# A change to a kernel

A Trainium2 kernel in raw Bass. Each change is traced through the code before it is run; then its result is given, and at the end why.

## The inputs

From the reference program:

~~~python
kernel_name = 'mk_gps_d1_gnn_r8_85d112'
~~~

The reference program's inputs, by name, type and shape:

~~~text
x: float32 [1250, 1024]
src: int32 [40000]
dst: int32 [40000]
L0_gnn_rms_w: float32 [1024]
L0_gnn_W_down: float32 [1024, 256]
L0_gnn_Wl: float32 [256, 256]
L0_gnn_Wr: float32 [256, 256]
L0_gnn_att: float32 [4, 64]
L0_gnn_W_up: float32 [256, 1024]
L0_mix_Wq: float32 [1024, 1024]
L0_mix_bq: float32 [1024]
L0_mix_Wk: float32 [1024, 1024]
L0_mix_bk: float32 [1024]
L0_mix_Wv: float32 [1024, 1024]
L0_mix_bv: float32 [1024]
L0_mix_Wo: float32 [1024, 1024]
L0_mix_bo: float32 [1024]
L0_ffn_gate_w: float32 [512, 1024]
L0_ffn_up_w: float32 [512, 1024]
L0_ffn_down_w: float32 [1024, 512]
L0_ffn_s_in: float32 [1]
L0_ffn_s_in_down: float32 [1]
~~~

## The kernel

This version passes the check below. Parts that the changes do not touch are left out, as marked.

~~~python
from contextlib import ExitStack
import concourse.bass as bass
from concourse import mybir
ALU = mybir.AluOpType
ACT = mybir.ActivationFunctionType
AX = mybir.AxisListType
F32 = mybir.dt.float32
I32 = mybir.dt.int32
BF16 = mybir.dt.bfloat16
F32R = mybir.dt.float32r
ds = bass.ds
N, D = 1250, 1024
# ... lines 13 to 16 left out
P = 128
# ... lines 18 to 26 left out
NG = NPAIR // GP
PB = 3
XW = HID + HEADS
PANELS = D // P
TILES = [(0, 418), (418, 416), (834, 416)]
SLOTS = 5
PERJ = 10
NJ = (NG - 1) // PERJ
# ... lines 35 to 39 left out
assert NC * C == N and NJ * PERJ + 1 == NG and NPAIR <= PB * P
# ... lines 41 to 44 left out
        self.eng, self.sem, self.base, self.n = eng, sem, 0, 0
    def mark(self, ins):
        self.n += 1
        ins.then_inc(self.sem, 1)
        return self.base + self.n
    def wait(self, value=None):
        self.eng.wait_ge(self.sem, self.base + self.n if value is None else value)
    def do(self, ins):
        self.mark(ins)
        self.wait()
def allocate(nc, ctx):
    k = Tensors()
    def sb(name, shape, dt=F32):
        return ctx.enter_context(nc.sbuf_tensor(name, shape, dt))
# ... lines 59 to 99 left out
    k.w_max = sb("w_max", [P, NJ, 3])
    k.w_scale = sb("w_scale", [P, 4, 3])
    k.bias_qkv = sb("bias_qkv", [P, 3, KC])
    k.part_iota = sb("part_iota", [P, 1])
    k.w_tile = k.score[:, :, :].rearrange("p (a i) h -> p a (i h)", a=3)
# ... lines 105 to 107 left out
def prepare(nc, a, k):
# ... lines 109 to 112 left out
    with ExitStack() as ctx:
        def S(name, shape, dt=F32):
# ... lines 115 to 117 left out
        def sem(name, ctx=ctx):
            return ctx.enter_context(nc.semaphore(name))
# ... lines 120 to 155 left out
        o.first = k.parts[0:C, 2 * N:3 * N]
        o.hit = k.parts[0:C, 3 * N:4 * N]
        o.before = S("before", [C, C])
# ... lines 159 to 238 left out
        with nc.Block() as block:
            @block.sync
            def _(sp):
                dst1 = a["dst"].rearrange("(a e) -> a e", a=1)
                sp.dma_start(o.dst_i[:, :], a["dst"].rearrange("(p t) -> p t", p=C)).then_inc(s_dsti, 16)
                sp.dma_start(o.next_i[0:C - 1, :], a["dst"][1:E - EC + 1].rearrange("(p t) -> p t", t=EC)).then_inc(s_dsti, 16)
                sp.dma_start(o.next_i[C - 1:C, 0:EC - 1], dst1[:, E - EC + 1:E]).then_inc(s_dsti, 16)
                sp.dma_start(o.next_i[C - 1:C, EC - 1:EC], dst1[:, E - 1:E]).then_inc(s_dsti, 16)
                sp.dma_start(o.src_i[:, :], a["src"].rearrange("(p t) -> p t", p=C)).then_inc(s_src, 16)
                for lst, name in ((src_list, "src"), (dst_list, "dst")):
                    flat = lst.rearrange("r t -> (r t)")
                    sp.dma_start(flat[0:E].rearrange("(p t) -> p t", p=C), a[name].rearrange("(p t) -> p t", p=C)).then_inc(s_list, 16)
                for c in range(XB):
                    sp.dma_start(x_rows[:, c, :], a["x"][C * c:C * c + C, :]).then_inc(s_x[c], 16)
                sp.dma_start(wd[:, :, :], a["L0_gnn_W_down"].rearrange("(k p) n -> p k n", p=P)).then_inc(s_w, 16)
                sp.dma_start(wlr[:, :, 0:HID], a["L0_gnn_Wl"].rearrange("(k p) n -> p k n", p=P)).then_inc(s_w, 16)
                sp.dma_start(wlr[:, :, HID:], a["L0_gnn_Wr"].rearrange("(k p) n -> p k n", p=P)).then_inc(s_w, 16)
                sp.dma_start(rms_col[:, :], a["L0_gnn_rms_w"].rearrange("(k p) -> p k", p=P), allow_slow_non_contiguous=True).then_inc(s_w, 16)
                sp.dma_start(att06[:, :], a["L0_gnn_att"].rearrange("(a h) d -> a (h d)", a=1).to_broadcast([P, HID])).then_inc(s_w, 16)
                for i, name in enumerate(("L0_mix_bq", "L0_mix_bk", "L0_mix_bv")):
                    sp.dma_start(bias_qkv[:, i, :], a[name].rearrange("(k p) -> p k", p=P), allow_slow_non_contiguous=True).then_inc(s_w, 16)
                sp.wait_ge(s_pad, 2)
                for i, lst in enumerate((src_list, dst_list)):
                    flat = lst.rearrange("(a r) t -> a (r t)", a=1)
                    sp.dma_start(flat[:, E:ROWS * TE].rearrange("a (n w) -> a n w", w=PAD),
                                 pad_i[:, i:i + 1, :].to_broadcast([1, (ROWS * TE - E) // PAD, PAD])).then_inc(s_list, 16)
            @block.gpsimd
            def _(pool):
# ... lines 267 to 271 left out
                with pool.If(pool.value_load(o.unsorted[0:1, 0:1]) > 0):
# ... lines 273 to 281 left out
                    with pool.Fori(0, EC) as t:
# ... lines 283 to 286 left out
                        pool.nop().then_inc(s_tick0, 1)
                        for i, lst in enumerate((src_list, dst_list)):
                            nc.gpsimd.indirect_dma_start(
                                out=lst.rearrange("r (t a) -> (r t) a", a=1),
                                out_offset=bass.IndirectOffsetOnAxis(ap=o.pos_now[:, 0:1], axis=0),
                                in_=o.val_now[:, i:i + 1], in_offset=None).then_inc(s_scat, 16)
                        pool.wait_ge(s_scat, 32 * t + 32)
            @block.tensor
            def _(pe):
                pe.wait_ge(s_ocon, 1)
                pe.wait_ge(s_bad, 1)
                pe.matmul(ps_c[:, 0:1], o.one_c[:, :], o.bad[:, :], start=True, stop=True).then_inc(s_sum, 1)
                pe.wait_ge(s_flag, 1)
                with pe.If(pe.value_load(o.unsorted[0:1, 0:1]) > 0):
                    pe.wait_ge(s_ocon, 4)
                    pe.wait_ge(s_hist, 1)
                    for bank, lhs in enumerate((o.before, o.one_c)):
                        for i, (lo, width) in enumerate(TILES):
                            m = pe.matmul(o_ps[bank][i][:, 0:width], lhs[:, 0:C], o.count[:, lo:lo + width], start=True, stop=True)
                    m.then_inc(s_base, 1)
            @block.vector
            def _(v):
# ... lines 309 to 313 left out
                v.tensor_reduce(o.bad[:, :], scratch[:, :], AX.X, ALU.add).then_inc(s_bad, 1)
# ... lines 315 to 321 left out
                with v.If(v.value_load(o.unsorted[0:1, 0:1]) > 0):
# ... lines 323 to 336 left out
                    q.do(v.tensor_tensor_scan(o.first, o.base, o.hit, 0.0, ALU.add, ALU.add))
                    q.do(v.tensor_tensor(o.first, o.first, o.base, ALU.subtract))
                    for i, (lo, width) in enumerate(TILES):
                        q.mark(v.tensor_tensor(o.base[:, lo:lo + width], o.first[:, lo:lo + width], o_ps[0][i][:, 0:width], ALU.add))
                    q.wait()
                    start = q.base + q.n
                    with v.Fori(0, EC) as t:
# ... lines 344 to 346 left out
                        q.do(v.tensor_reduce(o.pos_f[:, ds(t, 1)], o.hit, AX.X, ALU.add))
# ... lines 348 to 350 left out
        with nc.Block() as block:
            @block.sync
            def _(sp):
                for c in range(XB, NC):
                    sp.wait_ge(s_tr, c - XB + 1)
                    sp.dma_start(x_rows[:, c % XB, :], a["x"][C * c:C * c + C, :]).then_inc(s_x[c], 16)
                sp.wait_ge(s_tile, 2)
                sp.dma_start(chunk_list.rearrange("b p -> p b"), chunk_i[:, :], allow_slow_non_contiguous=True).then_inc(s_crow, 16)
                sp.wait_ge(s_crow, 16)
                sp.dma_start(chunk_row[:, :], chunk_list.rearrange("(a b) p -> a (b p)", a=1)).then_inc(s_crow, 16)
                sp.wait_ge(s_local, 1)
                sp.dma_start(local_rows.rearrange("(b p) t -> p b t", b=PB), local_b[:, :, :]).then_inc(s_crow, 16)
                for c in range(NC):
                    sp.wait_ge(s_rowx, c + 1)
                    sp.dma_start(xl_rows[C * c:C * c + C, :], xl_keep[:, c, :]).then_inc(s_store[c % 2], 16)
                sp.wait_ge(s_crow, 48)
                sp.wait_ge(s_list, 64)
                sp.wait_ge(s_src, 16)
                for i in range(2):
                    sp.wait_ge(s_store[i], 16 * (NC // 2))
            @block.gpsimd
            def _(pool):
                g = Steps(pool, s_g)
                g.do(nc.gpsimd.memset(ident[:, :], 0.0))
                g.do(nc.gpsimd.affine_select(out=ident[:, :], in_=ident[:, :], compare_op=ALU.not_equal, fill=1.0,
                                             base=0, pattern=[[-1, P]], channel_multiplier=1))
                nc.gpsimd.tensor_copy(ident_b[:, :], ident[:, :]).then_inc(s_const, 1)
                nc.gpsimd.memset(ones[:, :], 1.0).then_inc(s_const, 1)
                nc.gpsimd.iota(pair_iota[:, :], pattern=[[P, PB]], base=0, channel_multiplier=1,
                               allow_small_or_imprecise_dtypes=True).then_inc(s_const, 1)
                nc.gpsimd.iota(part_iota[:, :], pattern=[[1, 1]], base=0, channel_multiplier=1,
                               allow_small_or_imprecise_dtypes=True).then_inc(s_const, 1)
                nc.gpsimd.iota(nine[:, :], pattern=[[1, NC - 1]], base=1, channel_multiplier=0,
                               allow_small_or_imprecise_dtypes=True).then_inc(s_const, 1)
                nc.gpsimd.memset(kv[:, :, :], 0.0).then_inc(s_const, 1)
                pool.wait_ge(s_tile, 1)
                pool.wait_ge(s_list, 64)
                for b in range(PB):
                    for rows, lst in ((rows_d, dst_list), (rows_s, src_list)):
                        nc.gpsimd.indirect_dma_start(
                            out=rows[:, b, :], out_offset=None, in_=lst,
                            in_offset=bass.IndirectOffsetOnAxis(ap=tile_i[:, b:b + 1], axis=0)).then_inc(s_rows, 16)
                for c in range(NC):
                    pool.wait_ge(s_hi, c + 1)
                    nc.gpsimd.tensor_tensor(xr_parts[:, c, 1, :], xr[:, c % 2, :], xr_parts[:, c, 0, :].bitcast(F32),
                                            ALU.subtract).then_inc(s_parts, 1)
            @block.tensor
            def _(pe):
# ... lines 399 to 448 left out
            @block.scalar
            def _(act):
# ... lines 451 to 492 left out
            @block.vector
            def _(v):
# ... lines 495 to 510 left out
                def statistics(half):
                    cs = slice(half * XB, half * XB + XB)
                    def inv_root(i, dst):
                        v.sem_inc(s_sq, 1)
                        v.wait_ge(s_root, 2 * half + i + 1)
                        q.do(v.reciprocal(sm[:, 4, cs], sm[:, 2 * i + 1, cs]))
# ... lines 517 to 547 left out
                def tables(c):
# ... lines 549 to 552 left out
                    q.mark(v.tensor_reduce(xl_keep[:, c, HID:XW], prod[:, :].rearrange("p (a b) -> p a b", b=DH), AX.X, ALU.add))
# ... lines 554 to 556 left out
                    q.do(v.tensor_reduce(zred[:, :], zsum[:, :].rearrange("p (a b) -> p a b", b=DH), AX.X, ALU.add))
# ... lines 558 to 596 left out
                    if c == XB:
                        pair_lists()
                v.wait_ge(s_lt, 1)
                q.mark(v.tensor_copy(src_idx[:, :], ps_t[:, 0, 0, 0:PB * P]))
                q.do(v.tensor_copy(dst_local[:, :], ps_t[:, 1, 0, 0:PB * P]))
def weight_rows(a):
    return [a["L0_ffn_gate_w"].rearrange("o (b i) -> (o b) i", b=2),
            a["L0_ffn_up_w"].rearrange("o (b i) -> (o b) i", b=2),
            a["L0_ffn_down_w"]]
def score(nc, a, k):
# ... lines 607 to 613 stand in the diff
    ROLE_K, ROLE_V, ROLE_Q = 0, 1, 2
    ITEMS = [(j, role) for j in range(PANELS) for role in (ROLE_K, ROLE_V, ROLE_Q)]
    NI, NTILE = len(ITEMS), 3 * len(ITEMS)
    GU = NG - 2
    UNITS = [KC * NTILE * g // GU for g in range(GU)] + [KC * NTILE] * 3
    GS, LB = 5, 2
    def group_of(unit):
        return max(g for g in range(GU) if UNITS[g] <= unit)
    DONE = [group_of(KC * t + KC - 1) for t in range(NTILE)]
    FIRST = [group_of(KC * t) for t in range(NTILE)]
    tiles_of = lambda role: [t for t in range(NTILE) if ITEMS[t // 3][1] == role]
    K_TILES, V_TILES, Q_TILES = (tiles_of(r) for r in (ROLE_K, ROLE_V, ROLE_Q))
    E_TILES = sorted(K_TILES + Q_TILES)
# ... lines 627 to 636 left out
    t_index = {(what, j, i): n for n, (_, what, j, i) in enumerate(T_PLAN)}
    LAST_G = max(g for g, *_ in T_PLAN) + 2
    with ExitStack() as ctx:
        def sb(name, shape, dt=F32):
            return ctx.enter_context(nc.sbuf_tensor("score_" + name, shape, dt))
        def ps(name, shape):
            return ctx.enter_context(nc.psum_tensor("score_" + name, shape, F32))
        def sem(name):
            return ctx.enter_context(nc.semaphore("score_" + name))
        gath = sb("gath", [P, GS, GP, XW])
        zb = sb("zb", [P, 2, GP * HID])
        neg_iota = sb("neg_iota", [C, 1])
        e16 = sb("e16", [P, GP * HEADS])
        local_bc = sb("local_bc", [C, 2, LB, GP * TE], BF16)
        mask_t = sb("mask_t", [C, 2, GP * TE], F32R)
        w_raw = sb("w_raw", [P, KC, P])
        w_hi = sb("w_hi", [P, 2, KC, P], F32R)
        w_lo = sb("w_lo", [P, 2, KC, P], F32R)
        e_tile = sb("e_tile", [P, TILES[0][1]])
        k_t = sb("k_t", [P, N])
        v_t = sb("v_t", [P, N])
# ... lines 658 to 664 stand in the diff
        s_gath = k.s_gath
        s_kept = [sem(f"s_kept{i}") for i in range(GS)]
        s_loc = [sem(f"s_loc{i}") for i in range(2)]
        s_mt = sem("s_mt")
        s_dist = sem("s_dist")
        s_xr = sem("s_xr")
        s_z = sem("s_z")
        s_abs = sem("s_abs")
        s_sc = sem("s_sc")
        s_raw = sem("s_raw")
        s_whi = sem("s_whi")
        s_wlo = sem("s_wlo")
        s_mix = sem("s_mix")
        s_out = sem("s_out")
        s_phi = sem("s_phi")
# ... lines 680 to 687 stand in the diff
            @block.sync
            def _(sp):
                sp.sem_clear(k.old_sems)
                def local(b):
                    if b >= 2:
                        sp.wait_ge(s_mt, LB * (b - 1))
                    groups = min(LB, NG - LB * b)
                    sp.dma_start(local_bc[:, b % 2, 0:groups, :].rearrange("p g t -> p (g t)"),
                                 local_flat[:, LB * b * GP * TE:(LB * b + groups) * GP * TE].to_broadcast([C, groups * GP * TE])
                                 ).then_inc(s_loc[b % 2], 16)
                def keep(g):
                    sp.wait_ge(s_gath[g % GS], 64 * (g // GS + 1))
                    sp.dma_start(k.edge_rows[g, :, :], gath[:, g % GS, :, :].rearrange("p q d -> p (q d)")).then_inc(s_kept[g % GS], 16)
                def load_weights(i):
                    j, role = ITEMS[i]
# ... lines 703 to 712 stand in the diff
                    sp.wait_ge(s_phi, E_TILES.index(t) + 1)
                    sp.dma_start(k.phi_rows[j, :, lo:lo + width], q_tile[:, n % 3, 0:width]).then_inc(s_qkept[n % 3], 16)
# ... lines 715 to 721 stand in the diff
                    if g < NG:
                        keep(g)
# ... lines 724 to 732 stand in the diff
                sp.wait_ge(s_raw, 16 * NI)
                for i in range(3):
                    sp.wait_ge(s_qkept[i], 16 * PANELS)
                for i in range(GS):
                    sp.wait_ge(s_kept[i], 16 * len(range(i, NG, GS)))
            @block.gpsimd
            def _(pool):
                nc.gpsimd.tensor_scalar(neg_iota[:, :], k.part_iota[0:C, :], -1.0, None, ALU.mult).then_inc(s_init, 1)
                for g in range(NG):
                    if g >= GS:
                        pool.wait_ge(s_sc, g - GS + 1)
                        pool.wait_ge(s_kept[g % GS], 16 * (g // GS))
                    for q in range(GP):
                        nc.gpsimd.indirect_dma_start(
                            out=gath[:, g % GS, q, :], out_offset=None, in_=xl_rows,
                            in_offset=bass.IndirectOffsetOnAxis(ap=src_idx[:, g * GP + q:g * GP + q + 1], axis=0)
                        ).then_inc(s_gath[g % GS], 16)
            @block.tensor
            def _(pe):
                chunk_regs = [[pe.alloc_register(f"score_chunk{i}_{q}") for q in range(GP)] for i in range(2)]
# ... lines 753 to 768 left out
                def panel_units(first, last):
                    for m in range(first, last):
# ... lines 771 to 819 left out
            @block.scalar
            def _(act):
# ... lines 822 to 889 left out
            @block.vector
            def _(v):
# ... lines 892 to 900 left out
                def reduce(g):
                    z = zb[:, g % 2, :].rearrange("p (q d) -> p q d", q=GP)
                    v.wait_ge(s_abs, g + 1)
                    own.do(v.tensor_tensor(z, z, att_b[:, :].unsqueeze(1).to_broadcast([P, GP, HID]), ALU.mult))
                    own.do(v.tensor_reduce(e16[:, :], zb[:, g % 2, :].rearrange("p (a d) -> p a d", d=DH), AX.X, ALU.add))
                    v.tensor_tensor(k.score[:, g * GP:(g + 1) * GP, :], e16[:, :].rearrange("p (q h) -> p q h", q=GP),
                                    gath[:, g % GS, :, HID:XW], ALU.add).then_inc(s_sc, 1)
                def phi(t):
                    lo, width = TILES[t % 3]
                    dst = k_t[:, lo:lo + width] if t in K_TILES else q_tile[:, Q_TILES.index(t) % 3, 0:width]
                    v.wait_ge(s_out, t + 1)
                    v.scalar_tensor_tensor(out=dst, in0=e_tile[:, 0:width], scalar=1.0, in1=dst, op0=ALU.min, op1=ALU.add).then_inc(s_phi, 1)
# ... lines 913 to 922 stand in the diff
                    if g + 1 < NG:
                        add(g + 1)
                    for t in E_TILES:
                        if g == DONE[t] + 1:
                            phi(t)
                    if g < NG:
                        reduce(g)
# ... lines 930 to 938 stand in the diff
    with ExitStack() as ctx:
        def sb(name, shape, dt=F32):
            return ctx.enter_context(nc.sbuf_tensor("max_" + name, shape, dt))
        def ps(name, shape):
            return ctx.enter_context(nc.psum_tensor("max_" + name, shape, F32))
# ... lines 944 to 949 stand in the diff
        pen_f = sb("pen_f", [P, PB, HEADS, TE])
        pen_b = sb("pen_b", [P, PB, HEADS, TE])
        same = sb("same", [P, PB, TE - 1])
        ends = sb("ends", [P, PB, 4, HEADS])
        rows = sb("rows", [HEADS, 4, PB * P])
        on = sb("on", [HEADS, 3, PB * P])
        cond = sb("cond", [HEADS, 6, PB * P])
        back = sb("back", [P, 3, PB, HEADS])
        edge_pen = sb("edge_pen", [P, 2, PB, TE])
        last_t = sb("last_t", [P, PB, TE])
        last = sb("last", [P, PB * P])
        diff = sb("diff", [P, PB * P, HEADS])
        top_last = sb("top_last", [P, PB * P, HEADS])
        ps_a = ps("ps_a", [P, PB, W])
# ... lines 964 to 969 stand in the diff
        s_v = sem("s_v")
        s_ends = sem("s_ends")
        s_on = sem("s_on")
        s_m = sem("s_m")
        s_diff = sem("s_diff")
        s_exp = sem("s_exp")
# ... lines 976 to 986 stand in the diff
                nc.gpsimd.tensor_tensor(k.ext[:, :, 9 + HEADS:9 + 2 * HEADS], top_last[:, 0:NPAIR, :],
                                        k.ext[:, :, HEADS:2 * HEADS].bitcast(F32), ALU.subtract)
            @block.tensor
            def _(pe):
                pe.wait_ge(s_pad, 1)
                for b in range(PB):
                    for h in range(HEADS):
                        t = pe.transpose(ps_a[:, b, h * TE:(h + 1) * TE], k.score[:, b * P:(b + 1) * P, h], k.ident[:, :])
                t.then_inc(s_tr, 1)
                pe.wait_ge(s_ends, 1)
                for b in range(PB):
                    for i in range(4):
                        t = pe.transpose(ps_r[0:HEADS, i, b * P:(b + 1) * P], ends[:, b, i, :], k.ident[:, :])
                t.then_inc(s_tr, 1)
                pe.wait_ge(s_on, 1)
                for i in range(3):
                    for b in range(PB):
                        t = pe.transpose(ps_l[:, (i * PB + b) * HEADS:(i * PB + b + 1) * HEADS],
                                         on[:, i, b * P:(b + 1) * P], k.ident[0:HEADS, 0:HEADS])
                t.then_inc(s_tr, 1)
                pe.wait_ge(s_m, 1)
                for b in range(PB):
                    for h in range(HEADS):
                        lo = (b * HEADS + h) * TE
                        pe.transpose(ps_a[:, b, h * TE:(h + 1) * TE], top[:, lo:lo + TE], k.ident[:, :])
                    t = pe.transpose(ps_r[:, 0, b * P:(b + 1) * P], last_t[:, b, :], k.ident[:, :])
                t.then_inc(s_tr, 1)
            @block.scalar
            def _(act):
                act.wait_ge(s_tr, 1)
                act.activation(flat(peak_t[:, :, :]), flat(ps_a[:, :, :]), ACT.Copy).then_inc(s_cp, 1)
                act.wait_ge(s_tr, 2)
                act.activation(rows[:, :, :], ps_r[0:HEADS, :, 0:PB * P], ACT.Copy).then_inc(s_cp, 1)
                act.wait_ge(s_tr, 3)
                act.activation(back[:, :, :, :].rearrange("p a b c -> p (a b c)"), ps_l[:, 0:3 * PB * HEADS], ACT.Copy).then_inc(s_cp, 1)
                act.wait_ge(s_tr, 4)
                act.activation(last[:, :], ps_r[:, 0, 0:PB * P], ACT.Copy).then_inc(s_cp, 1)
                act.wait_ge(s_diff, 1)
                act.activation(k.prob[:, :, :], diff[:, :, :], ACT.Exp).then_inc(s_prob, 1)
                act.wait_ge(s_prob, 1)
                act.activation(k.ext[:, :, 0:HEADS], k.prob[:, 0:NPAIR, :], ACT.Copy).then_inc(s_exp, 1)
                act.activation(k.ext[:, :, HEADS:2 * HEADS], top_last[:, 0:NPAIR, :], ACT.Copy).then_inc(s_exp, 1)
                act.wait_ge(s_exp, 2)
# ... lines 1030 to 1036 stand in the diff
                    s3 = same[:, b, :].unsqueeze(1).to_broadcast([P, HEADS, TE - 1])
                    q.mark(v.tensor_scalar(pen_f[:, b, :, 1:], s3, BIG, BIG, ALU.mult, ALU.subtract))
                    q.mark(v.tensor_scalar(pen_b[:, b, :, 0:TE - 1], s3, BIG, BIG, ALU.mult, ALU.subtract))
                q.mark(v.memset(pen_f[:, :, :, 0:1], -BIG))
                q.mark(v.memset(pen_b[:, :, :, TE - 1:TE], -BIG))
                q.mark(v.tensor_scalar(last_t[:, :, 0:TE - 1], same[:, :, :], -1.0, 1.0, ALU.mult, ALU.add))
                for i, end in ((0, 0), (1, TE - 1)):
                    q.mark(v.tensor_tensor(edge_pen[:, i, :, :], key[:, :, :], key[:, :, end:end + 1].to_broadcast([P, PB, TE]),
                                           ALU.is_equal))
                    q.mark(v.tensor_copy(ends[:, :, 2 + i, :], key[:, :, end:end + 1].to_broadcast([P, PB, HEADS])))
                q.wait()
                q.mark(v.tensor_scalar(edge_pen[:, :, :, :].rearrange("p a b c -> p (a b c)"),
                                       edge_pen[:, :, :, :].rearrange("p a b c -> p (a b c)"), BIG, BIG, ALU.mult, ALU.subtract))
                v.wait_ge(s_cp, 1)
                q.do(v.tensor_tensor_scan(fwd[:, :], pen_f[:, :, :, :].rearrange("p a b c -> p (a b c)"), flat(peak_t[:, :, :]),
                                          -BIG, ALU.add, ALU.max))
                q.do(v.tensor_tensor_scan(top[:, ::-1], pen_b[:, :, :, :].rearrange("p a b c -> p (a b c)")[:, ::-1], fwd[:, ::-1],
                                          -BIG, ALU.add, ALU.max))
                top4 = top[:, :].rearrange("p (b h e) -> p b h e", b=PB, h=HEADS)
                for b in range(PB):
                    q.mark(v.tensor_copy(ends[:, b, 0, :], top4[:, b, :, TE - 1]))
# ... lines 1058 to 1063 stand in the diff
                q.mark(v.memset(on[:, 2, R - 1:R], 0.0))
                q.mark(v.memset(cond[:, 2:4, 0:1], -BIG))
                q.mark(v.memset(cond[:, 4:6, R - 1:R], -BIG))
                q.mark(v.tensor_tensor(on[:, 2, 0:R - 1], last_key[:, 0:R - 1], first_key[:, 1:R], ALU.is_equal))
                q.do(v.tensor_tensor(cond[:, 0, :], first_key, last_key, ALU.is_equal))
                goes, one = on[:, 2, 0:R - 1], cond[:, 0, :]
                q.do(v.tensor_tensor(cond[:, 2, 1:R], goes, one[:, 0:R - 1], ALU.mult))
                q.do(v.tensor_tensor(cond[:, 4, 0:R - 1], goes, one[:, 1:R], ALU.mult))
                q.do(v.tensor_scalar(cond[:, 2, 1:R], cond[:, 2, 1:R], BIG, BIG, ALU.mult, ALU.subtract))
                q.do(v.tensor_scalar(cond[:, 4, 0:R - 1], cond[:, 4, 0:R - 1], BIG, BIG, ALU.mult, ALU.subtract))
                q.do(v.tensor_scalar(cond[:, 1, 0:R - 1], goes, BIG, BIG, ALU.mult, ALU.subtract))
# ... lines 1075 to 1077 left out
                q.do(v.tensor_tensor_scan(on[:, 1, ::-1], cond[:, 4, ::-1], cond[:, 5, ::-1], -BIG, ALU.add, ALU.max))
                v.sem_inc(s_on, 1)
                v.wait_ge(s_cp, 3)
                for i in range(2):
                    for b in range(PB):
                        for h in range(HEADS):
                            q.mark(v.scalar_tensor_tensor(out=top4[:, b, h, :], in0=edge_pen[:, i, b, :],
                                                          scalar=back[:, i, b, h:h + 1], in1=top4[:, b, h, :],
                                                          op0=ALU.add, op1=ALU.max))
                    q.wait()
                q.do(v.tensor_scalar(last_t[:, :, TE - 1:TE], back[:, 2, :, 0:1], -1.0, 1.0, ALU.mult, ALU.add))
# ... lines 1089 to 1094 stand in the diff
                    pairs = slice(b * P, (b + 1) * P)
                    q.mark(v.tensor_tensor(diff[:, pairs, :], k.score[:, pairs, :], m, ALU.subtract))
                    q.mark(v.tensor_tensor(top_last[:, pairs, :], m,
                                           last[:, pairs].unsqueeze(2).to_broadcast([P, P, HEADS]), ALU.mult))
                q.wait()
# ... lines 1100 to 1105 stand in the diff
        self.nb = 1024 // 16
        self.blocks = lambda ap: ap.rearrange("p (n s) -> p n s", s=16)
        self.wide = lambda i: small[:, i, :].unsqueeze(2).to_broadcast([P, self.nb, 16])
    def scales(self, x, sixth):
        v, q = self.v, self.q
        t, p2, sc8, inv = (self.small[:, i, :] for i in range(4))
        q.do(v.tensor_reduce(self.amax, self.blocks(x), AX.X, ALU.max, apply_absolute_value=True))
        q.do(v.tensor_scalar(t, self.amax, sixth, 448.0, ALU.mult, ALU.min))
        q.do(v.tensor_scalar(p2.bitcast(I32), t.bitcast(I32), EXPM, None, ALU.bitwise_and))
        q.do(v.tensor_scalar(p2, p2, 2.0 ** -6, 1.5 * 2.0 ** 20, ALU.max, ALU.mult))
        q.do(v.tensor_tensor(sc8, t, p2, ALU.add))
        q.do(v.tensor_tensor(sc8, sc8, p2, ALU.subtract))
        q.do(v.tensor_scalar(t, sc8, 2.0 ** -20, None, ALU.max))
        q.do(v.reciprocal(inv, t))
    def scaled(self, x, scale_up):
        v, q, a = self.v, self.q, self.work[0]
        q.do(v.scalar_tensor_tensor(out=self.blocks(a), in0=self.blocks(x), scalar=scale_up, in1=self.wide(3),
                                    op0=ALU.mult, op1=ALU.mult))
# ... lines 1124 to 1136 left out
class Quantiser:
    def __init__(self, v, steps, amax, small, work):
        self.v, self.q, self.amax, self.small, self.work = v, steps, amax, small, work
    def scales(self, x, rows, width, scale, scale_up):
# ... lines 1141 to 1145 left out
        q.do(v.tensor_reduce(amax, blocks(x), AX.X, ALU.max, apply_absolute_value=True))
# ... lines 1147 to 1153 left out
        q.do(v.reciprocal(inv, t))
# ... lines 1155 to 1173 left out
        q.do(v.tensor_scalar(b, b, 1.0, 1.5 * 2.0 ** 22, ALU.max, ALU.mult))
        q.do(v.tensor_tensor(a, a, b, ALU.add))
        q.do(v.tensor_tensor(a, a, b, ALU.subtract))
    STEPS = 17
def aggregate(nc, a, k):
    w_rows = weight_rows(a)
    wo_dram = a["L0_mix_Wo"].rearrange("(k p) o -> k p o", p=P)
    ident = k.ident
    ext_flat = k.ext[:, :, :].rearrange("p i w -> p (i w)")
    NW, NM = 3 * NJ, 2 * PANELS
# ... lines 1184 to 1190 stand in the diff
        def ps(name, shape):
            return ctx.enter_context(nc.psum_tensor("agg_" + name, shape, F32))
        def sem(name):
            return ctx.enter_context(nc.semaphore("agg_" + name))
        gath = sb("gath", [P, GS, GP, XW])
        hot = sb("hot", [P, OS, GP, C], F32R)
        node_iota = sb("node_iota", [P, C])
        wo = sb("wo", [P, 2, D])
        work = sb("work", [P, 2, 1024])
        xq = sb("xq", [P, 2, 1024], BF16)
# ... lines 1201 to 1220 left out
        s_wo = [sem(f"s_wo{i}") for i in range(2)]
        s_dense = sem("s_dense")
        s_out = sem("s_out")
        s_wt = [sem(f"s_wt{i}") for i in range(2)]
        s_round = sem("s_round")
        s_prod = sem("s_prod")
        s_v = sem("s_v")
        s_den = sem("s_den")
        s_pself = sem("s_pself")
        s_own = sem("s_own")
# ... lines 1231 to 1236 stand in the diff
            def _(sp):
                def load_edges(g):
                    if g >= GS:
                        sp.wait_ge(s_agg, g - GS + 1)
                    sp.dma_start(gath[:, g % GS, :, :].rearrange("p q d -> p (q d)"), k.edge_rows[g, :, :]).then_inc(s_load[g % GS], 16)
                def load_wo(j):
                    if j >= 2:
                        sp.wait_ge(s_dense, order["m", 2 * j - 3] + 1)
                    sp.dma_start(wo[:, j % 2, :], wo_dram[j, :, :]).then_inc(s_wo[j % 2], 16)
                def load_pair(m):
# ... lines 1247 to 1249 left out
                    sp.dma_start(w_pair[m % 2].rearrange("p (t i) -> p t i", t=2),
                                 w_rows[kind][2 * j * P:(2 * j + 2) * P, :].rearrange("(t p) i -> p t i", p=P)).then_inc(s_wt[m % 2], 16)
# ... lines 1252 to 1255 left out
                load_edges(3)
                load_wo(0)
                load_wo(1)
                for g in range(4, GS):
                    load_edges(g)
                load_pair(1)
                sp.dma_start(k.own_rows[:, :, :], k.xl_rows[:, 0:HID].rearrange("(c p) f -> p c f", p=C)).then_inc(s_own_in, 16)
                for g in range(GS, NG):
                    load_edges(g)
                    for j in range(2, PANELS):
# ... lines 1266 to 1272 stand in the diff
            def _(pool):
# ... lines 1274 to 1279 stand in the diff
                    if c >= 2:
                        pool.wait_ge(s_gnn, c - 1)
                    nc.gpsimd.tensor_tensor(own_part[:, c % 2, :].rearrange("p (h d) -> p h d", h=HEADS),
                                            k.own_rows[:, c, :].rearrange("p (h d) -> p h d", h=HEADS),
                                            node[:, 3, c, :].unsqueeze(2).to_broadcast([C, HEADS, DH]), ALU.mult
                                            ).then_inc(s_own, 1)
            @block.tensor
            def _(pe):
                pe.wait_ge(s_const, 2)
                for b in range(6):
                    pe.matmul(ps_o[0:C, b, :], zeros[:, 0:C], zeros[:, :], start=True, stop=False, skip_group_check=True)
                chunk_regs = [[pe.alloc_register(f"agg_chunk{i}_{q}") for q in range(GP)] for i in range(2)]
# ... lines 1292 to 1320 left out
                for g in range(NG):
                    for n, (at, what, i) in enumerate(PLAN):
# ... lines 1323 to 1332 left out
                pe.wait_ge(s_out, len(PLAN))
# ... lines 1334 to 1340 left out
            @block.scalar
            def _(act):
# ... lines 1343 to 1360 left out
                for g in range(NG + 1):
                    if g < NG:
                        scale_rows(g)
                    for n, (at, what, i) in enumerate(PLAN):
# ... lines 1365 to 1367 left out
                                out_tile(n, i)
                            else:
                                out_mix(n, i)
                act.wait_ge(s_den, 1)
                act.activation(node[:, 2:4, :, :], node[:, 2:4, :, :], ACT.Exp).then_inc(s_pself, 1)
                for c in range(NC):
                    act.wait_ge(s_gt, c + 1)
                    act.activation(k.gnn_t[:, :, c * C:(c + 1) * C], ps_m[:, c % 2, 0:2 * C].rearrange("p (h n) -> p h n", h=2),
                                   ACT.Copy).then_inc(s_gtc, 1)
                act.wait_ge(s_gtc, NC)
# ... lines 1378 to 1388 stand in the diff
                    v.wait_ge(s_load[g % GS], 16 * (g // GS + 1))
                    rows = gath[:, g % GS, 0:DQ, 0:HID].rearrange("p q (h d) -> p q h d", h=HEADS)
                    v.tensor_tensor(rows, rows, k.prob[:, g * GP:g * GP + DQ, :].unsqueeze(3).to_broadcast([P, DQ, HEADS, DH]),
                                    ALU.mult).then_inc(s_weigh, 1)
                def one_hot(g):
                    if g >= OS:
                        v.wait_ge(s_agg, g - OS + 1)
                    v.tensor_tensor(hot[:, g % OS, :, :], node_iota[:, :].unsqueeze(1).to_broadcast([P, GP, C]),
                                    k.dst_local[:, g * GP:(g + 1) * GP].unsqueeze(2).to_broadcast([P, GP, C]), ALU.is_equal
                                    ).then_inc(s_hot, 1)
# ... lines 1399 to 1418 stand in the diff
                                v.wait_ge(s_dense, order["w", 2 * m - 3] + 1)
                            own.do(quant.product(xq[:, m % 2, :]))
                            v.sem_inc(s_prod, 1)
                v.wait_ge(s_agg, NG)
                extra = o_flat[0:C, EXTRA:EXTRA + EXTW * NC].rearrange("p (c w) -> p c w", w=EXTW)
                es = k.self_score[:, :, :]
                own.mark(v.tensor_copy(den[:, 0, :, :], extra[:, :, 9:13]))
                own.mark(v.tensor_copy(den[:, 1, :, :], extra[:, :, 13:17]))
                own.do(v.tensor_scalar(node[:, 0, :, 0:1], extra[:, :, 8:9], BIG, BIG, ALU.mult, ALU.subtract))
                own.mark(v.tensor_tensor(den[:, 0, :, :], den[:, 0, :, :], extra[:, :, 0:4], ALU.add))
# ... lines 1429 to 1439 left out
                own.do(v.reciprocal(node[:, 1, :, :], node[:, 0, :, :]))
                own.mark(v.tensor_tensor(node[:, 0, :, :], node[:, 2, :, :], node[:, 1, :, :], ALU.mult))
                own.do(v.tensor_tensor(node[:, 3, :, :], node[:, 3, :, :], node[:, 1, :, :], ALU.mult))
                v.wait_ge(s_prod, NP)
# ... lines 1444 to 1453 left out
def finish(nc, a, k, out):
    gnn_t, mix_w, ident_b = k.gnn_t, k.mix_w, k.ident_b
    with ExitStack() as ctx:
        def sb(name, shape, dt=F32):
            return ctx.enter_context(nc.sbuf_tensor("fin_" + name, shape, dt))
        def ps(name, shape, dt=F32):
            return ctx.enter_context(nc.psum_tensor("fin_" + name, shape, dt))
        def sem(name):
            return ctx.enter_context(nc.semaphore("fin_" + name))
# ... lines 1463 to 1517 left out
        with nc.Block() as block:
            @block.sync
            def _(sp):
# ... lines 1521 to 1546 left out
            @block.gpsimd
            def _(pool):
# ... lines 1549 to 1573 left out
            @block.tensor
            def _(pe):
# ... lines 1576 to 1626 left out
            @block.scalar
            def _(act):
# ... lines 1629 to 1657 left out
            @block.vector
            def _(v):
# ... lines 1660 to 1662 left out
                own.do(v.reciprocal(root[:, 6:8], fs[0:C, 0:2]))
                own.mark(v.tensor_scalar(fs[0:C, 5:7], k.w_scale[0:C, 3, 0:2], root[:, 6:7], None, ALU.mult))
                own.do(v.tensor_scalar(fs[0:C, 7:8], k.w_scale[0:C, 3, 2:3], root[:, 7:8], None, ALU.mult))
                quant_x.q = quant_h.q = own
                for c in range(NC + 1):
                    if c < NC:
# ... lines 1669 to 1683 left out
                        own.do(v.reciprocal(root[:, 2:3], root[:, 1:2]))
# ... lines 1685 to 1728 left out
~~~

## The check

Each version is built for the chip and then run in the instruction-level simulator with its race detector on. The run must end, and the outputs must be finite and agree with the reference within bounds. A version can fail by a data race, a semaphore race, a deadlock, NaN or inf, wrong values, a read of memory that it has not written, or a refusal by the build. The simulator fills memory that was never written with NaN and refuses most reads of bytes that still belong to an earlier tile.

## Change 1, to the kernel above

~~~diff
--- before.py
+++ after.py
@@ -607,7 +607,6 @@
     chunk_row, xr_parts, src_idx, xl_rows, local_rows = k.chunk_row, k.xr_parts, k.src_idx, k.xl_rows, k.local_rows
     x_hi, x_lo, kv, bias_qkv, att_b, ident = k.x_hi, k.x_lo, k.kv, k.bias_qkv, k.att_b, k.ident
     xr_flat = xr_parts.rearrange("p c s w -> p (c s w)")
-    w_rows = weight_rows(a)
     w_dram = [a[name].rearrange("(k p) o -> p k o", p=P) for name in ("L0_mix_Wk", "L0_mix_Wv", "L0_mix_Wq")]
     local_flat = local_rows.rearrange("(a r) t -> a (r t)", a=1)
     BATCH = [(0, 4), (4, 4), (8, 2)]
@@ -658,7 +657,6 @@
         q_tile = sb("q_tile", [P, 3, TILES[0][1]])
         k_rows = sb("k_rows", [C, NC, P])
         v_rows = sb("v_rows", [C, NC, P])
-        w_tile = sb("w_tile", [P, 512])
         ps_x = ps("ps_x", [P, 2, 2, 512])
         ps_m = ps("ps_m", [P, 3, 512])
         ps_t = ps("ps_t", [P, 512])
@@ -680,8 +678,6 @@
         s_qkept = [sem(f"s_qkept{i}") for i in range(3)]
         s_t = sem("s_t")
         s_tfree = sem("s_tfree")
-        s_wt = sem("s_wt")
-        s_wm = sem("s_wm")
         s_init = sem("s_init")
         s_v = sem("s_v")
         with nc.Block() as block:
@@ -703,10 +699,6 @@
                     if i:
                         sp.wait_ge(s_wlo, i)
                     sp.dma_start(w_raw[:, :, :], w_dram[role][:, :, j * P:(j + 1) * P]).then_inc(s_raw, 16)
-                def load_tile(n):
-                    if n:
-                        sp.wait_ge(s_wm, n)
-                    sp.dma_start(w_tile[:, :], w_rows[n % 3][n // 3 * P:(n // 3 + 1) * P, :]).then_inc(s_wt, 16)
                 def keep_phi(t):
                     n, j = Q_TILES.index(t), ITEMS[t // 3][0]
                     lo, width = TILES[t % 3]
@@ -715,7 +707,6 @@
                 local(0)
                 load_weights(0)
                 local(1)
-                load_tile(0)
                 for g in range(max(LAST_G, DONE[-1]) + 7):
                     if g % LB == 0 and g // LB >= 2 and g < NG:
                         local(g // LB)
@@ -724,9 +715,6 @@
                     for i in range(1, NI):
                         if g == (FIRST[3 * (i - 2)] + GS if i > 1 else 1):
                             load_weights(i)
-                    for n in range(1, 3 * NJ):
-                        if g == 3 * n + 6:
-                            load_tile(n)
                     for t in Q_TILES:
                         if g == DONE[t] + 6:
                             keep_phi(t)
@@ -913,10 +901,6 @@
                 def low(i):
                     v.wait_ge(s_whi, i + 1)
                     v.tensor_tensor(w_lo[:, i % 2, :, :], w_raw[:, :, :], w_hi[:, i % 2, :, :].bitcast(F32), ALU.subtract).then_inc(s_wlo, 1)
-                def peak(n):
-                    v.wait_ge(s_wt, 16 * (n + 1))
-                    v.tensor_reduce(k.w_max[:, n // 3, n % 3:n % 3 + 1], w_tile[:, :], AX.X, ALU.max,
-                                    apply_absolute_value=True).then_inc(s_wm, 1)
                 low(0)
                 add(0)
                 for g in range(max(LAST_G, NG) + 3):
@@ -930,9 +914,6 @@
                     for i in range(1, NI):
                         if g == (FIRST[3 * (i - 1)] if i > 1 else 0):
                             low(i)
-                    for n in range(3 * NJ):
-                        if g == 3 * n + 4:
-                            peak(n)
                 v.wait_ge(s_sc, NG)
 def maxima(nc, a, k):
     key = k.key_t
@@ -944,6 +925,9 @@
         def sem(name):
             return ctx.enter_context(nc.semaphore("max_" + name))
         W = HEADS * TE
+        w_rows = weight_rows(a)
+        NW, WS = 3 * NJ, 6
+        w_tile = sb("w_tile", [P, WS, 512])
         peak_t = sb("peak_t", [P, PB, W])
         fwd = sb("fwd", [P, PB * W])
         top = sb("top", [P, PB * W])
@@ -964,6 +948,7 @@
         ps_r = ps("ps_r", [P, 4, 512])
         ps_l = ps("ps_l", [P, 512])
         s_pad = sem("s_pad")
+        s_wt = [sem(f"s_wt{i}") for i in range(WS)]
         s_wm = sem("s_wm")
         s_tr = sem("s_tr")
         s_cp = sem("s_cp")
@@ -976,11 +961,15 @@
         s_prob = sem("s_prob")
         flat = lambda t: t.rearrange("p a b -> p (a b)")
         with nc.Block() as block:
+            @block.sync
+            def _(sp):
+                for n in range(NW):
+                    if n >= WS:
+                        sp.wait_ge(s_wm, n - WS + 1)
+                    sp.dma_start(w_tile[:, n % WS, :], w_rows[n % 3][n // 3 * P:(n // 3 + 1) * P, :]).then_inc(s_wt[n % WS], 16)
             @block.gpsimd
             def _(pool):
                 nc.gpsimd.memset(k.score[:, NPAIR:, :], 0.0).then_inc(s_pad, 1)
-                pool.wait_ge(s_wm, 1)
-                nc.gpsimd.partition_all_reduce(k.w_scale[:, 0, :], k.w_scale[:, 1, :], P, bass.bass_isa.ReduceOp.max)
                 pool.wait_ge(s_exp, 1)
                 nc.gpsimd.tensor_tensor(k.ext[:, :, 9:9 + HEADS], k.prob[:, 0:NPAIR, :], k.ext[:, :, 0:HEADS].bitcast(F32), ALU.subtract)
                 pool.wait_ge(s_exp, 2)
@@ -1030,7 +1019,11 @@
             @block.vector
             def _(v):
                 q = Steps(v, s_v)
-                v.tensor_reduce(k.w_scale[:, 1, :], k.w_max[:, :, :].rearrange("p j i -> p i j"), AX.X, ALU.max).then_inc(s_wm, 1)
+                def peaks(first, last):
+                    for n in range(first, last):
+                        v.wait_ge(s_wt[n % WS], 16 * (n // WS + 1))
+                        v.tensor_reduce(k.w_max[:, n // 3, n % 3:n % 3 + 1], w_tile[:, n % WS, :], AX.X, ALU.max,
+                                        apply_absolute_value=True).then_inc(s_wm, 1)
                 q.do(v.tensor_tensor(same[:, :, :], key[:, :, 1:], key[:, :, 0:TE - 1], ALU.is_equal))
                 spread = same[:, :, :].unsqueeze(2).to_broadcast([P, PB, HEADS, TE - 1])
                 for b in range(PB):
@@ -1058,6 +1051,7 @@
                     q.mark(v.tensor_copy(ends[:, b, 1, :], top4[:, b, :, 0]))
                 q.wait()
                 v.sem_inc(s_ends, 1)
+                peaks(0, 6)
                 v.wait_ge(s_cp, 2)
                 R = PB * P
                 trail, lead, first_key, last_key = (rows[:, i, :] for i in range(4))
@@ -1089,6 +1083,7 @@
                 q.do(v.scalar_tensor_tensor(out=last_t[:, :, :], in0=key[:, :, :], scalar=0.5, in1=last_t[:, :, :],
                                             op0=ALU.is_gt, op1=ALU.mult))
                 v.sem_inc(s_m, 1)
+                peaks(6, 12)
                 v.wait_ge(s_cp, 4)
                 for b in range(PB):
                     m = ps_a[:, b, :].rearrange("p (h i) -> p i h", h=HEADS)
@@ -1100,6 +1095,9 @@
                 v.sem_inc(s_diff, 1)
                 q.mark(v.tensor_copy(k.ext[:, :, 2 * HEADS], last[:, 0:NPAIR]))
                 q.do(v.tensor_scalar(k.ext[:, :, EXTW - 1], last[:, 0:NPAIR], 0.0, None, ALU.mult))
+                peaks(12, NW)
+                v.wait_ge(s_wm, NW)
+                q.do(v.tensor_reduce(k.w_scale[:, 1, :], k.w_max[:, :, :].rearrange("p j i -> p i j"), AX.X, ALU.max))
 class PairQuantiser:
     def __init__(self, v, steps, amax, small, work):
         self.v, self.q, self.amax, self.small, self.work = v, steps, amax, small, work
@@ -1184,7 +1182,8 @@
     GS, OS = 6, 4
     DQ = 2
     NP = NW // 2
-    PLAN = sorted([(6 * (n // 2) + 7 + 3 * (n % 2), "w", n) for n in range(NW)] + [(3 * i + 3, "m", i) for i in range(NM)])
+    LATE = 3
+    PLAN = sorted([(6 * (n // 2) + LATE + 7 + 3 * (n % 2), "w", n) for n in range(NW)] + [(3 * i + 3, "m", i) for i in range(NM)])
     with ExitStack() as ctx:
         def sb(name, shape, dt=F32):
             return ctx.enter_context(nc.sbuf_tensor("agg_" + name, shape, dt))
@@ -1231,6 +1230,7 @@
         s_gnn = sem("s_gnn")
         s_gt = sem("s_gt")
         s_gtc = sem("s_gtc")
+        s_max = sem("s_max")
         order = {(what, i): n for n, (_, what, i) in enumerate(PLAN)}
         with nc.Block() as block:
             @block.sync
@@ -1266,7 +1266,7 @@
                         if g == PLAN[order["m", 2 * j - 3]][0] + GS:
                             load_wo(j)
                     for m in range(2, NP):
-                        if g == 6 * m - 2:
+                        if g == 6 * m + LATE - 2:
                             load_pair(m)
                 sp.wait_ge(s_own_in, 16)
             @block.gpsimd
@@ -1274,6 +1274,8 @@
                 nc.gpsimd.iota(node_iota[:, :], pattern=[[1, C]], base=0, channel_multiplier=0,
                                allow_small_or_imprecise_dtypes=True).then_inc(s_const, 1)
                 nc.gpsimd.memset(zeros[:, :], 0.0).then_inc(s_const, 1)
+                nc.gpsimd.partition_all_reduce(k.w_scale[:, 0, :], k.w_scale[:, 1, :], P, bass.bass_isa.ReduceOp.max)
+                pool.nop().then_inc(s_max, 1)
                 pool.wait_ge(s_own_in, 16)
                 pool.wait_ge(s_own, 1)
                 for c in range(NC):
@@ -1378,11 +1380,13 @@
             @block.vector
             def _(v):
                 own = Steps(v, s_v)
-                own.do(v.reciprocal(k.w_scale[:, 3, :], k.w_scale[:, 0, :]))
-                own.do(v.tensor_scalar(k.w_scale[:, 1, :], k.w_scale[:, 3, :], 2688.0, None, ALU.mult))
-                own.do(v.tensor_scalar(k.w_scale[:, 2, :], k.w_scale[:, 1, :], 1.0 + 2.0 ** -22, None, ALU.mult))
-                own.mark(v.reciprocal(k.w_scale[:, 3, :], k.w_scale[:, 1, :]))
-                own.do(v.tensor_scalar(k.w_scale[:, 1, :], k.w_scale[:, 1, :], 1.0 / 6.0, None, ALU.mult))
+                def weight_scales():
+                    v.wait_ge(s_max, 1)
+                    own.do(v.reciprocal(k.w_scale[:, 3, :], k.w_scale[:, 0, :]))
+                    own.do(v.tensor_scalar(k.w_scale[:, 1, :], k.w_scale[:, 3, :], 2688.0, None, ALU.mult))
+                    own.do(v.tensor_scalar(k.w_scale[:, 2, :], k.w_scale[:, 1, :], 1.0 + 2.0 ** -22, None, ALU.mult))
+                    own.mark(v.reciprocal(k.w_scale[:, 3, :], k.w_scale[:, 1, :]))
+                    own.do(v.tensor_scalar(k.w_scale[:, 1, :], k.w_scale[:, 1, :], 1.0 / 6.0, None, ALU.mult))
                 v.wait_ge(s_const, 2)
                 quant = PairQuantiser(v, own, amax[:, :], small, [work[:, i, :] for i in range(2)])
                 def weigh(g):
@@ -1399,20 +1403,22 @@
                 for g in range(NG):
                     weigh(g)
                     one_hot(g)
-                    m = g // 6
-                    if m < NP:
+                    m = (g - LATE) // 6
+                    if g == LATE:
+                        weight_scales()
+                    if 0 <= m < NP:
                         kind = m // 4
-                        if g % 6 == 0:
+                        if (g - LATE) % 6 == 0:
                             v.wait_ge(s_wt[m % 2], 16 * (m // 2 + 1))
                             quant.scales(w_pair[m % 2], k.w_scale[:, 1, kind:kind + 1])
-                        elif g % 6 == 1:
+                        elif (g - LATE) % 6 == 1:
                             quant.scaled(w_pair[m % 2], k.w_scale[:, 2, kind:kind + 1])
                             v.sem_inc(s_round, 1)
-                        elif g % 6 == 2:
+                        elif (g - LATE) % 6 == 2:
                             quant.step()
-                        elif g % 6 == 3:
+                        elif (g - LATE) % 6 == 3:
                             quant.push()
-                        elif g % 6 == 4:
+                        elif (g - LATE) % 6 == 4:
                             quant.pull()
                         else:
                             if m >= 2:
~~~

### Trace

1. Hunks in order.
 - `score`: removes `w_rows`, `w_tile` [P,512], `s_wt`, `s_wm`, `load_tile`, `peak` and their calls on SP and Vector.
 - `maxima` allocations: adds `w_rows`, `NW, WS = 3 * NJ, 6`, `w_tile` [P,6,512], and six `s_wt`.
 - `maxima` SP: a new block loads NW tiles.
 - `maxima` GpSimd: removes the wait on `s_wm` and `partition_all_reduce` on `k.w_scale`.
 - `maxima` Vector: removes the early reduction; adds `peaks(0, 6)`, `peaks(6, 12)`, `peaks(12, NW)` and a final reduction into `k.w_scale[:, 1, :]`.
 - `aggregate`: `LATE = 3` shifts the "w" entries of PLAN and `load_pair`; `s_max` is new.
 - `aggregate` GpSimd: `partition_all_reduce`, then `pool.nop().then_inc(s_max, 1)`.
 - `aggregate` Vector: the scale chain becomes `weight_scales()`, run at g == 3; the quantiser phases use g - LATE.

2. Removal in `score`. Every printed user of the old `s_wt` and `s_wm` there is deleted together: `load_tile` waited on `s_wm`, `peak` waited on `s_wt`. No printed wait is left on a removed semaphore. `k.w_max` is now written only in `maxima`.

3. Tile ring in `maxima`. Does a load overwrite a slot that is still being read?
 - n = 0..5 load slots 0..5 with no wait.
 - n = 6 waits `s_wm` >= 1, so the reduction of tile 0 has completed before slot 0 is rewritten.
 - n = 12 waits `s_wm` >= 7, which covers tile 6, the previous user of slot 0.
 - The last n waits NW - 6, covering the tile six before it.
 Vector waits `16 * (n // WS + 1)` on `s_wt[n % WS]`: 16 for n = 0, 32 for n = 6. Two loads of one slot are never in flight together, since n + 6 is issued only after tile n was consumed. So each value can be met in only one way. This closes.

4. Could SP and Vector block each other? `peaks(0, 6)` needs tiles 0 to 5, which wait on nothing. `peaks(6, 12)` needs `s_wm` up to 6, all given by the first call. In the last call, tile n needs only the reduction of n - 6, which Vector has issued earlier. The waits on `s_cp` that stand between come from Scalar and Tensor, which do not depend on `s_wm`. `s_ends` and `s_m` are incremented before the calls that follow them. No cycle.

5. Coverage of `k.w_max`. Tile n writes column (n // 3, n % 3), for n from 0 to 3·NJ - 1, which covers all of [P, NJ, 3]. The final reduction is behind `v.wait_ge(s_wm, NW)`, and `q.do` waits for its own completion. So `k.w_scale[:, 1, :]` is complete before Vector leaves the block.

6. Space. `w_tile` grows to 6·512·4 = 12288 bytes per partition. With TE = 128, HEADS = 4 and PB = 3, the printed `maxima` buffers come to about 71 KB, so about 83.3 KB with the new one. The new printed scratch in `score` is about 84.7 KB with GP = 4 and HID = 256. Those constants are inferred and the persistent allocations are partly left out, so an exact total cannot be formed. Nothing printed shows an overflow.

7. The LATE shift. The shapes imply NJ = 8, NG = 81, NW = 24 and NP = 12.
 - First trip: g = 3 gives m = 0, phase 0; g = 8 is phase 5, the product; "w" 0 stands at 0 + 3 + 7 = 10. The old gap was the same: 5, then 7.
 - g = 0..2 gives m = -1, and `0 <= m` excludes it.
 - Middle, m = 5: `load_pair` at g = 31, scales at 33, product at 38, "w" at 40 and 43.
 - Last, m = 11: load at 67, scales at 69, product at 74, "w" 23 at 66 + 3 + 7 + 3 = 79, inside range(81).
 Does Scalar still reach the last entry? Its loop is `range(NG + 1)`, so even one step of delay, 80, is inside. Its exact condition is left out.

8. Reuse of `xq`. Before the product of m, Vector waits `order["w", 2 * m - 3] + 1`, which is the second "w" of pair m - 2, at plan step 6(m - 2) + 13 = 6m + 1. The product runs at 6m + 8. `order` is rebuilt from the shifted PLAN, so the counts follow it. The "m" entries fall on multiples of 3 and the "w" entries on 1 modulo 3, so no new tie arises. `load_wo` counts use the same dictionary and its wait precedes any later load that it needs. This closes as far as the printed lines go.

9. First use of the scales. At g = 3, `weight_scales()` comes before `quant.scales(w_pair[0], k.w_scale[:, 1, 0:1])`. Inside it, each operation that reads an earlier one's result is separated from it by `own.do`. The chain waits on `s_max` >= 1.

10. Who gives `s_max`? The lines are:
 `nc.gpsimd.partition_all_reduce(k.w_scale[:, 0, :], k.w_scale[:, 1, :], P, bass.bass_isa.ReduceOp.max)`
 `pool.nop().then_inc(s_max, 1)`
 The increment is attached to the nop, not to the all-reduce. Does a nop on the GpSimd queue complete only after the all-reduce has? The Trainium skill's page on PSUM says that a nop is a sequencer instruction: the sequencer waits only until earlier instructions were dispatched, so a semaphore raised by a trailing nop does not signal completion. It asks for the increment on the producing instruction, or on a drain.

11. Is there another ordering between the all-reduce and Vector? Before it GpSimd issues an iota and a memset, each raising `s_const`. Those increments precede the all-reduce and cover nothing of it. After it come `pool.wait_ge(s_own_in, 16)` and `s_own` work, neither of which `weight_scales` waits for. Vector's other waits before g = 3 (`s_load`, `s_const`) come from DMA loads and from the two earlier GpSimd operations. None orders it.

12. The accesses left unordered. GpSimd writes `k.w_scale[:, 0, :]`, which Vector's `v.reciprocal(k.w_scale[:, 3, :], k.w_scale[:, 0, :])` reads. GpSimd also reads `k.w_scale[:, 1, :]`, which Vector's next `tensor_scalar` overwrites. In the old code the all-reduce sat in the `maxima` block and its user in the next block, so the end of the block stood between them; now both are in one block. Would the work of `weigh(0..3)` hide it? That delays Vector in time but gives no order, and a race detector looks for order.

13. Does the start of the all-reduce itself close? Its input was written in `maxima` behind `q.do`, in an earlier block, by Vector. The risk is only on the completion side. Whether the builder expands `partition_all_reduce` into something with an internal completion wait is not printed; the Trainium skill does not say that it does.

14. Weighing. The tile ring, counts, shifted plan and space show no fault. The only break found is the handoff of the all-reduce through a nop, which leaves a read after write and a write after read on `k.w_scale` between GpSimd and Vector unordered. The forecast is a data race reported there first. What remains for a pass is that the simulator may retire a GpSimd nop only after the all-reduce.

Verdict before the run: it fails with a data race (chance of passing: 30 in 100).

### Result

The version failed with a data race.

~~~text
RaceCondition: Single-core race (core 0)
READ(w_scale) without proper synchronization with prior op WRITE(w_scale) which is Pool instruction #364, but this READ is only synchronized with Pool instructions through #362.
Prior Instruction I-12951 :  PL PartitionAllReduce out=[dt.float32@w_scale_set:[[12, 128], [1, 3]]] in=[dt.float32@w_scale_set+3:[[12, 128], [1, 3]]] isa_opcode=240 verify=True op_name=PartitionAllReduce _channels=128 _reduce_op=ReduceOp.max 
Current Instruction I-20233 : DVE Reciprocal wait:S[agg_s_max]>=1 out=[dt.float32@w_scale_set+9:[[12, 128], [1, 3]]] in=[dt.float32@w_scale_set:[[12, 128], [1, 3]]]  update:S[agg_s_v]++1
~~~

## Trying a fix

Step 10 found this, and step 12 named the accesses: PartitionAllReduce is Pool #364, while the DVE Reciprocal, even behind `agg_s_max` >= 1, is synchronized with Pool only through #362. The increment belongs on `partition_all_reduce`, whose completion Vector needs.

~~~diff
--- before.py
+++ after.py
@@ -1275,6 +1275,5 @@
                                allow_small_or_imprecise_dtypes=True).then_inc(s_const, 1)
                 nc.gpsimd.memset(zeros[:, :], 0.0).then_inc(s_const, 1)
-                nc.gpsimd.partition_all_reduce(k.w_scale[:, 0, :], k.w_scale[:, 1, :], P, bass.bass_isa.ReduceOp.max)
-                pool.nop().then_inc(s_max, 1)
+                nc.gpsimd.partition_all_reduce(k.w_scale[:, 0, :], k.w_scale[:, 1, :], P, bass.bass_isa.ReduceOp.max).then_inc(s_max, 1)
                 pool.wait_ge(s_own_in, 16)
                 pool.wait_ge(s_own, 1)
~~~

With the increment raised at the all-reduce's completion, `s_max` >= 1 orders both its write of row 0 and its read of row 1 before `weight_scales()`. The count stays 1 and no space changes. The risks are that the builder of `partition_all_reduce` returns nothing that takes `then_inc`, since no printed line uses it so, or that a later fault in the shifted plan was hidden. Both weigh less than the direct repair. Chance of passing: 84 in 100.

The patched version passed the check.

The pass confirms that `partition_all_reduce` accepts `then_inc` and that the increment at its completion orders Vector's accesses; the patched version was not run on a chip. The patch cures the fault and gives up no printed part of the change. No second fault showed in the shifted plan. `pool.nop().then_inc(s_tick0, 1)` has the same form, but the lines before it are left out, so whether it needs mending stays open.

## Why change 1 failed

The rule that decides the case is on the Trainium skill's PSUM page: an update attached to an engine instruction fires on that instruction's completion, while a nop waits only for the dispatch of what stands before it. Before the change, the end of the `maxima` block protected these lines.

By the same page a chip can let Vector read `k.w_scale[:, 0, :]` before the all-reduce has written the maxima there, and so form wrong scales; not run on a chip.

The trace in hindsight. The forecast was right, by the right cause. Step 10 decided it, with steps 11 and 12 ruling out any other order; the message names the write-read pair of step 12. The result settles the doubt of step 13 and the remainder of step 14: the all-reduce appears as one Pool instruction, and the nop did not order it. The pass of the patched version fits the findings of steps 3, 4, 8 and 9, though it tested none of them alone. Steps 6 and 7 rested on inferred constants, and step 7 left Scalar's exact condition open.

To carry over. When an engine operation and its consumer on another engine have no block end between them, check that the consumer waits on an increment that fires only after the operation has completed, for example one on the producing instruction or one on a drain after it. A trailing `nop` with neither a wait on that completion nor a drain before it signals only dispatch.
